# A change to a kernel

A Trainium2 kernel in Tile for eight cores. Each change is traced through the code before it is run; then its result is given, and at the end why.

## The inputs

From the reference program:

~~~python
kernel_name = 'mk_adj_preln_d2_adj_1024_4aee23'
def setup_float32(seed: int = 0):
    np.random.seed(seed)
    _w = jnp.asarray
    def _rec_inputs():
        import jax
        import jax.numpy as jnp
        _gk = jax.random.key(0)
        x = -0.0003929 + 0.9999 * jax.random.normal(jax.random.fold_in(_gk, 1), (32, 512, 1024), jnp.float32)
        _a = jax.random.bernoulli(jax.random.fold_in(_gk, 2), 0.015625, (512, 512))
        _a = jnp.logical_or(_a, jnp.swapaxes(_a, -1, -2))
        _a = jnp.logical_or(_a, jnp.eye(512, dtype=bool))
        _af = _a.astype(jnp.float32)
        _af = _af * jax.random.uniform(jax.random.fold_in(_gk, 3), (512, 512), jnp.float32, 0.05, 0.198159)
        adj = _af
        return x, adj
    x, adj = _rec_inputs()
    def _L0_gnn_setup():
        import jax, jax.numpy as jnp
        import numpy as np
        NEG_SLOPE = 0.01
        key = jax.random.key(0)
        k1, k2, k3, k4, k5 = jax.random.split(key, 5)
        B, C, N, O = (32, 512, 1024, 512)
        x = jax.random.normal(k1, (B, C, N), dtype=jnp.float32)
        wq = jax.random.normal(k2, (C,), dtype=jnp.float32) * (1.0 / np.sqrt(C))
        wk = jax.random.normal(k3, (C,), dtype=jnp.float32) * (1.0 / np.sqrt(C))
        wm = jax.random.normal(k4, (O, C), dtype=jnp.float32) * (1.0 / np.sqrt(C))
        bm = jax.random.normal(k5, (O,), dtype=jnp.float32) * 0.01
        return {'x': x, 'wq': wq, 'wk': wk, 'wm': wm, 'bm': bm}
    _L0_gnn_all = _L0_gnn_setup()
    _L0_gnn_in = {k: v for k, v in _L0_gnn_all.items() if k in ('wq', 'wk', 'bm', )}
    del _L0_gnn_all
    def _L1_gnn_setup():
        import jax, jax.numpy as jnp
        import numpy as np
        DIM = 199
        K_HOP = 3
        def _khop_support(n, k):
            A = np.eye(n, dtype=np.float64)
            idx = np.arange(n)
            A[idx, (idx + 1) % n] = 1.0
            A[(idx + 1) % n, idx] = 1.0
            S = np.linalg.matrix_power(A, k)
            return (S > 0).astype(np.float32)
        key = jax.random.key(0)
        kx, kk = jax.random.split(key)
        batch, n, f = (256, DIM, 1024)
        x = jax.random.normal(kx, (batch, n, f), dtype=jnp.float32)
        support = jnp.asarray(_khop_support(n, K_HOP))
        limit = float(np.sqrt(6.0 / (n + n)))
        kernel = jax.random.uniform(kk, (n, n), minval=-limit, maxval=limit, dtype=jnp.float32)
        bias = jnp.zeros((f,), dtype=jnp.float32)
        return {'x': x, 'support': support, 'kernel': kernel, 'bias': bias}
    _L1_gnn_all = _L1_gnn_setup()
    _L1_gnn_in = {k: v for k, v in _L1_gnn_all.items() if k in ('bias', )}
    del _L1_gnn_all
    return {
        "x": x,
        "adj": adj,
        "L0_gnn_wq": _L0_gnn_in["wq"],
        "L0_gnn_wk": _L0_gnn_in["wk"],
        "L0_gnn_bm": _L0_gnn_in["bm"],
        "L1_gnn_bias": _L1_gnn_in["bias"],
    }
def setup_inputs():
    return {k: jnp.asarray(v).astype(jnp.bfloat16) for k, v in setup_float32(0).items()}
~~~

## The kernel

This version passes the check below.

~~~python
import concourse.bass as bass
from concourse import mybir
from concourse.libnrt import get_dma_mask_from_physical, logical_to_physical_core_id, PhysicalAddress
from concourse.masks import make_identity
BF = mybir.dt.bfloat16
F32 = mybir.dt.float32
AF = mybir.ActivationFunctionType
ALU = mybir.AluOpType
AX = mybir.AxisListType
NB = 4
C = 512
N = 1024
P = 128
KC = C // P
NJ = N // P
HB = 512
EPS = 1e-5
WARM = (8, 4)
FULL = slice(0, N)
PRM = {
    "E1": [[0, 1, 1, 0, 0, 0, 0, 0], [0, 1, 1, 0, 0, 0, 1, 0], [1, 0, 1, 1, 1, 0, 1, 0], [1, 1, 1, 0, 1, 0, 1, 1]],
    "E2": [[1, 1, 0, 0, 1, 1, 0, 1], [0, 0, 1, 0, 1, 0, 0, 0], [1, 1, 0, 1, 0, 1, 0, 1], [1, 1, 0, 1, 1, 0, 1, 0]],
    "UVD": [[0, 0, 1, 0], [0, 1, 0, 1], [1, 0, 0, 0], [0, 0, 0, 1]],
    "HD": [[0, 0, 0, 0], [0, 1, 0, 1], [0, 1, 0, 0], [1, 1, 0, 0]],
    "RA": [[1, 0, 1, 0], [1, 1, 0, 1], [1, 0, 0, 0], [0, 0, 0, 0]],
    "GD": [[1, 0, 0, 0], [0, 0, 0, 0], [0, 0, 0, 0], [0, 0, 0, 0]],
    "T": [49.4, 73.6, 88.3, 131.9],
    "chain": [-78.9, 43.4, 60.8, 76.0],
    "ln1": [[-30.9, -62.8, -55.8, -47.2], [-16.2, 2.6, -15.0, -14.0], [112.3, 25.3, 109.0, 137.0], [200.9, 190.5, 124.3, 176.4]],
    "E": [-70.4, 84.7, 102.6, 59.0],
    "Estep": [7.7, 1.7, 4.9, 4.9],
    "G": [[-3.9, -52.0, 7.0, 22.0], [-49.4, 15.3, 9.2, -0.1], [27.7, 71.2, 80.4, 18.3], [226.3, 231.6, 181.7, 215.5]],
    "psq": [-53.4, -28.7, 77.7, 98.9],
    "l1": [49.3, 81.1, 103.0, 200.6],
    "y": [38.3, -5.9, -68.8, -73.8],
    "ao": [19.3, -31.6, -47.8, -81.7],
    "bias": [115.6, 123.7, -63.0, 15.9],
    "z": [-64.9, -14.1, 3.0, 39.4],
    "W": [15.9, 76.9],
    "enter": -99.0,
    "l1x": 146.0,
    "lo": [[2.1 * c + .5 * (m if c < 3 else (m + 1) % 4) for m in range(4)] for c in range(4)],
    "enters": [36.0, 86.0],
    "TA": [1, 1],
}
def input_shard_spec():
    return {"x": (("core_a", "core_b", "hbm"), None, None)}
def _rank0(arm):
    base = arm.logical - arm.logical % 8
    phys = logical_to_physical_core_id(base, arm.node_id_4, trn_type="TRN2")
    pa = PhysicalAddress.from_phys(phys, node_id=arm.node_id_4)
    return pa, get_dma_mask_from_physical(arm.pa.phys, phys)
def _incs(arm):
    res = {}
    for r in range(1, 8):
        ph = logical_to_physical_core_id(arm.logical + r, arm.node_id_4, trn_type="TRN2")
        res[r] = bin(get_dma_mask_from_physical(ph, arm.pa.phys)).count("1")
    return res
LAT = {"PE": 0.19, "DVE": 0.14, "ACT": 0.14, "POOL": 0.09, "X": 0.0, "N": 0.0}
SAME = {"PE": 0.0, "DVE": 0.13, "ACT": 0.12, "POOL": 0.1, "X": 0.0, "N": 0.0}
class Plan:
    def __init__(self):
        self.ops = []
        self.w = {}
        self.r = {}
    def add(self, eng, dur, due, reads, writes, fn, at=0.0):
        i = len(self.ops)
        deps = set()
        for k in reads:
            if k in self.w:
                deps.add(self.w[k])
        for k in writes:
            if k in self.w:
                deps.add(self.w[k])
            deps.update(self.r.get(k, ()))
        for k in reads:
            self.r.setdefault(k, set()).add(i)
        for k in writes:
            self.w[k] = i
            self.r[k] = set()
        deps.discard(i)
        self.ops.append((eng, dur, due, deps, fn, at, writes))
    def order(self):
        n = len(self.ops)
        users = [[] for _ in range(n)]
        left = [0] * n
        for i, o in enumerate(self.ops):
            left[i] = len(o[3])
            for d in o[3]:
                users[d].append(i)
        ready = {e: {} for e in LAT}
        free = {e: 0.0 for e in LAT}
        start, end = [0.0] * n, [0.0] * n
        def release(i):
            eng, _, _, deps, _, at, _ = self.ops[i]
            t = at
            for d in deps:
                de = self.ops[d][0]
                t = max(t, end[d] + (SAME[eng] if de == eng else LAT[de]))
            ready[eng][i] = t
        for i in range(n):
            if not left[i]:
                release(i)
        out = []
        while True:
            best = None
            for e, q in ready.items():
                if not q:
                    continue
                t = max(free[e], min(q.values()))
                if best is None or t < best[0]:
                    best = (t, e)
            if best is None:
                break
            t, e = best
            q = ready[e]
            i = min((k for k, v in q.items() if v <= t + 1e-9), key=lambda k: (self.ops[k][2], k))
            del q[i]
            start[i] = t
            end[i] = t + self.ops[i][1]
            free[e] = end[i]
            out.append(i)
            for u in users[i]:
                left[u] -= 1
                if not left[u]:
                    release(u)
        assert len(out) == n
        return sorted(out, key=lambda k: (start[k], k)), start, end
class Env:
    pass
def build(v):
    nc = v.nc
    pl = Plan()
    add = pl.add
    def T(b):
        return PRM["T"][b]
    add("X", 0, 0, [], ["adj"], None, 3.2)
    for b in range(NB):
        for c in range(KC):
            add("X", 0, 0, [], [("x", b, c)], None, (1.65, 4.0, 4.8, 5.6)[c] if b == 0 else 7.05 + .8 * (4 * b - 4 + c))
    add("DVE", .1, 0, [], ["warm"], lambda: nc.vector.memset(v.warm[:], 0.0))
    add("DVE", .1, 0, [], ["sel0"], lambda: nc.vector.memset(v.sel[:], 0.0))
    add("DVE", .01, 0, [], ["nhalf"], lambda: nc.vector.memset(v.nhalf[:], -0.5))
    add("DVE", .01, 0, [], ["ones1"], lambda: nc.vector.memset(v.ones1[:], 1.0))
    add("DVE", .05, 0, [], ["onesb"], lambda: nc.vector.memset(v.onesb[:], 1.0))
    add("DVE", .14, 1, [], ["D"], lambda: nc.vector.memset(v.D[:], 0.0))
    add("DVE", .14, 1, [], ["Dz"], lambda: nc.vector.memset(v.Dz[:], 0.0))
    add("DVE", .1, 0, [], ["onesf"], lambda: nc.vector.memset(v.onesf[:], 1.0))
    add("POOL", .4, 0, [], ["ident"], lambda: make_identity(nc, v.ident[:]))
    add("POOL", 1.95, 0, ["sel0"], ["sel"], lambda: nc.gpsimd.affine_select(
        out=v.sel[:], in_=v.sel[:], compare_op=ALU.not_equal, fill=1.0, base=0,
        pattern=[[-1, 2 * NJ], [0, P]], channel_multiplier=1))
    add("POOL", .5, 0, [], ["identf"], lambda: make_identity(nc, v.identf[:]))
    add("DVE", .07, T(0) + 5, [], ["bm"], lambda: nc.vector.tensor_copy(v.bm[:], v.bm16[:]), 6.0)
    add("POOL", 4.0, PRM["W"][1], ["adj"], ["W"], lambda: nc.gpsimd.tensor_tensor(v.W[:], v.adj_sb[:], v.adj_sb[:], op=ALU.mult), PRM["W"][0])
    def warm_up(n, due, reads):
        def f():
            for i in range(n):
                nc.tensor.matmul(v.uc[:, 0:C], v.warm[:, 0:P], v.warm[:], start=i == 0, stop=i == n - 1)
        add("PE", .33 * n, due, ["warm"] + reads, ["uc"], f)
    warm_up(WARM[0], 0, [])
    def transposes():
        for c in range(KC):
            for o in range(KC):
                nc.tensor.transpose(v.pt()[:, c, o * P:(o + 1) * P], v.adj_sb[:, o, c * P:(c + 1) * P], v.ident[:])
    add("PE", .9, 3, ["adj", "ident"], ["A0"], transposes)
    warm_up(WARM[1], 6, ["A0"])
    for g in range(2):
        eng = nc and (nc.scalar.copy if PRM["TA"][g] else nc.vector.tensor_copy)
        add("ACT" if PRM["TA"][g] else "DVE", .9 if PRM["TA"][g] else .6, 4, ["A0"], [("adjT", g)],
            lambda g=g, eng=eng: eng(v.adjT[:, 2 * g:2 * g + 2, :], v.pt()[:, 2 * g:2 * g + 2, :]))
    def ln_scal(key, due, mv, ve, rstd, nmr, st):
        add("DVE", .08, due, [(key, "st", 0), (key, "st", 1)], [(key, "mv")], lambda: nc.vector.bn_aggr(mv, st))
        add("POOL", .175, due, [(key, "mv")], [(key, "ve")], lambda: nc.gpsimd.tensor_scalar(ve, mv[:, 1:2], EPS, None, op0=ALU.add))
        add("POOL", .505, due, [(key, "ve"), "nhalf"], [(key, "rstd")], lambda: nc.gpsimd.tensor_tensor(rstd, ve, v.nhalf[:], op=ALU.pow))
        add("POOL", .235, due, [(key, "mv"), (key, "rstd")], [(key, "nmr")],
            lambda: nc.gpsimd.tensor_scalar(nmr, mv[:, 0:1], rstd, -1.0, op0=ALU.mult, op1=ALU.mult))
    def ln_smalls(key):
        w = v.lnw[:, v.nln(), :]
        return w[:, 12:14], w[:, 14:15], w[:, 15:16], w[:, 16:17], w[:, 0:12].rearrange("p (a b) -> p a b", a=2)
    def normed(key, due, src, dst, rk, wk, rstd, nmr, on_dve):
        r = [rk, (key, "rstd"), (key, "nmr")]
        if on_dve:
            add("DVE", .46, due, r, [(key, "n")], lambda: nc.vector.tensor_scalar(dst, src, rstd, nmr, op0=ALU.mult, op1=ALU.add))
            add("DVE", .34, due, [(key, "n")], [wk], lambda: nc.vector.tensor_scalar(dst, dst, 0.0, None, op0=ALU.max))
        else:
            add("ACT", 1.135, due, r, [wk], lambda: nc.scalar.activation(dst, src, AF.Relu, bias=nmr, scale=rstd))
    def ln1(b, c, due, on_dve=False):
        key = ("ln1", b, c)
        mv, ve, rstd, nmr, st = ln_smalls(key)
        x, h = v.x[b], v.h[b % 2]
        for s in range(2):
            add("DVE", .603, due, [("x", b, c)], [(key, "st", s)], lambda s=s: nc.vector.bn_stats(st[:, s, :], x[:, c, s * HB:(s + 1) * HB]))
        ln_scal(key, due, mv, ve, rstd, nmr, st)
        normed(key, due, x[:, c, :], h[:, c, :], ("x", b, c), ("h", b % 2, c), rstd, nmr, on_dve)
    def psq(b, c, due):
        h = v.h[b % 2]
        def f():
            for j in range(NJ):
                nc.tensor.matmul(v.uc[:, 2 * j:2 * j + 2], h[:, c, j * P:(j + 1) * P], v.wqk[:, :, c],
                                 start=c == 0 and j == 0, stop=c == KC - 1 and j == NJ - 1, skip_group_check=True)
        add("PE", .24, due, [("h", b % 2, c)], ["uc", ("psq", b, c)], f)
    def bcast(D, q0, rk, dst, s, slot, wk, due, on_dve=False):
        pu = v.uc if slot == "uc" else v.uz
        add("PE", .269, due, [rk, "onesb"], [slot],
            lambda: nc.tensor.matmul(pu[:], v.onesb[:], D[:, q0 + 4 * s:q0 + 4 * s + 4, :], start=True, stop=True))
        if on_dve:
            add("DVE", .6, due, [slot], [wk], lambda: nc.vector.tensor_copy(dst[:, s * HB:(s + 1) * HB], pu[:]))
        else:
            add("ACT", .48, due, [slot], [wk], lambda: nc.scalar.copy(dst[:, s * HB:(s + 1) * HB], pu[:]))
    def spread(nr, src, D, rk, wk, due):
        add("DVE", .07 + .53 * nr / 8, due, [rk, "sel"], [wk], lambda: nc.vector.tensor_tensor(
            D[0:nr, 0:nr, :], v.sel[0:nr, 0:nr, :], src.unsqueeze(1).to_broadcast([nr, nr, P]), op=ALU.mult))
    def chain(b, due):
        w = v.chw[:, b, :]
        qk = w[:, 0:16].rearrange("p (j t) -> p j t", t=2)
        m1, qm, t2m, uv, dq, AC = w[:, 16:17], w[:, 17:18], w[:, 18:34], w[:, 34:50], w[:, 50:58], w[:, 58:74].rearrange("p (t j) -> p t j", t=2)
        mx, uvT = v.mx[b], v.uvT[b]
        K = ("ch", b)
        add("DVE", .08, due, ["uc"], [(K, "qk")], lambda: nc.vector.tensor_copy(qk, v.uc[:, 0:16].rearrange("p (j t) -> p j t", t=2)))
        add("DVE", .08, due, [(K, "qk")], [(K, "m1")], lambda: nc.vector.tensor_reduce(m1, qk[:, :, 0], axis=AX.X, op=ALU.max))
        add("PE", .13, due, [(K, "m1"), "identf"], ["uc"], lambda: nc.tensor.transpose(v.uc[0:1, 0:P], m1, v.identf[:]))
        add("DVE", .2, due, ["uc"], [(K, "mx")], lambda: nc.vector.tensor_reduce(mx[:], v.uc[0:1, 0:P], axis=AX.X, op=ALU.max))
        add("PE", .16, due, [(K, "mx"), "onesf"], ["uc"], lambda: nc.tensor.matmul(v.uc[:, 0:1], v.onesf[:], mx[:], start=True, stop=True))
        add("DVE", .07, due, ["uc"], [(K, "qm")], lambda: nc.vector.tensor_copy(qm, v.uc[:, 0:1]))
        add("DVE", .135, due, [(K, "qm"), (K, "qk")], [(K, "ta")], lambda: nc.vector.tensor_scalar(t2m[:, 0:NJ], qk[:, :, 1], qm, 0.0, op0=ALU.add, op1=ALU.min))
        add("DVE", .135, due, [(K, "qm"), (K, "qk")], [(K, "tb")], lambda: nc.vector.tensor_scalar(t2m[:, NJ:], qk[:, :, 1], qm, 0.0, op0=ALU.add, op1=ALU.max))
        add("DVE", .135, due, [(K, "qm"), (K, "qk")], [(K, "dq")], lambda: nc.vector.tensor_scalar(dq, qk[:, :, 0], qm, None, op0=ALU.subtract))
        add("ACT", .1, due, [(K, "ta")], [(K, "u")], lambda: nc.scalar.activation(uv[:, 0:NJ], t2m[:, 0:NJ], AF.Exp, scale=0.99))
        add("ACT", .1, due, [(K, "tb")], [(K, "v")], lambda: nc.scalar.activation(uv[:, NJ:], t2m[:, NJ:], AF.Exp, scale=-0.99))
        add("ACT", .1, due + .01, [(K, "dq")], [("C", b)], lambda: nc.scalar.activation(AC[:, 1, :], dq, AF.Exp, scale=0.01))
        add("ACT", .1, due + .01, [(K, "dq")], [("A", b)], lambda: nc.scalar.activation(AC[:, 0, :], dq, AF.Exp, scale=1.0))
        add("PE", .13, due, [(K, "u"), (K, "v"), "identf"], ["uc"], lambda: nc.tensor.transpose(v.uc[0:2 * NJ, 0:P], uv, v.identf[:]))
        add("DVE", .2, due, ["uc"], [(K, "uvT")], lambda: nc.vector.tensor_copy(uvT[:], v.uc[0:2 * NJ, 0:P]))
        spread(2 * NJ, uvT[:], v.D, (K, "uvT"), "D", due)
        for i in (1, 0):
            for s in range(2):
                bcast(v.D, i * NJ, "D", v.UV[b % 2][i], s, "uz" if b == 0 and s == 1 else "uc", ("UV", b % 2, i, s), due + .02,
                      on_dve=PRM["UVD"][b][(1 - i) * 2 + s])
        v.AC[b] = AC
    def e_chunk(b, j, due):
        AC, (U, V), E = v.AC[b], v.UV[b % 2], v.E[b % 2]
        i = v.ne()
        t1, t2 = v.t1[i % 3], v.t2[i % 3]
        rv = [("UV", b % 2, 1, 0), ("UV", b % 2, 1, 1), ("C", b)]
        ru = [("UV", b % 2, 0, 0), ("UV", b % 2, 0, 1), ("A", b)]
        if PRM["E1"][b][j]:
            add("ACT", 1.04, due, rv, [("t1", i % 3)], lambda: nc.scalar.activation(t1[:], V[:], AF.Copy, scale=AC[:, 1, j:j + 1]))
        else:
            add("DVE", .395, due, rv, [("t1", i % 3)], lambda: nc.vector.tensor_scalar(t1[:], V[:], AC[:, 1, j:j + 1], None, op0=ALU.mult))
        if PRM["E2"][b][j]:
            add("ACT", 1.04, due, ru, [("t2", i % 3)], lambda: nc.scalar.activation(t2[:], U[:], AF.Copy, scale=AC[:, 0, j:j + 1]))
        else:
            add("DVE", .395, due, ru, [("t2", i % 3)], lambda: nc.vector.tensor_scalar(t2[:], U[:], AC[:, 0, j:j + 1], None, op0=ALU.mult))
        add("DVE", .603, due, [("t1", i % 3), ("t2", i % 3)], [("E", b % 2, j)], lambda: nc.vector.tensor_tensor(E[:, j, :], t1[:], t2[:], op=ALU.max))
    def g_mm(b, jj, slot, due, i, c):
        h = v.h[b % 2]
        add("PE", .269, due, [("h", b % 2, c), ("adjT", c // 2)], [(slot, "w"), slot] if (i, c) == (0, 0) else [(slot, "w")],
            lambda: nc.tensor.matmul(v.big(slot)[:, i * C:(i + 1) * C], h[:, c, (2 * jj + i) * P:(2 * jj + i + 1) * P], v.adjT[:, c, :], start=c == 0, stop=c == KC - 1))
    def g_out(b, jj, slot, due):
        GT = v.GT[b % 2]
        dve = PRM["GD"][b][jj]
        add("DVE" if dve else "ACT", 1.135 if dve else .905, due, [(slot, "w"), slot], [("GT", b % 2, jj)],
            lambda: (nc.vector.tensor_copy if dve else nc.scalar.copy)(GT[:, 2 * jj:2 * jj + 2, :], v.big(slot)[:].rearrange("p (a b) -> p a b", a=2)))
    def g_slice(b, jj, slot, due):
        for i in range(2):
            for c in range(KC):
                g_mm(b, jj, slot, due, i, c)
        g_out(b, jj, slot, due)
    def agg(b):
        GT, E, x, psz = v.GT[b % 2], v.E[b % 2], v.x[b], v.uz
        t0 = T(b)
        last = b == NB - 1
        zinv = v.zinv[b % 2]
        zT = v.zT[b]
        def z_mm(j):
            for m in range(NJ):
                nc.tensor.matmul(psz[:, m:m + 1], E[:, j, m * P:(m + 1) * P], v.ones1[:],
                                 start=j == 0 and m == 0, stop=j == NJ - 1 and m == NJ - 1, skip_group_check=True)
        for j in range(NJ):
            add("PE", .16, t0 - 1 + PRM["z"][b] + .1 * j, [("E", b % 2, j), "ones1"], ["uz"], lambda j=j: z_mm(j))
        zc = v.chw[:, b, 74:82]
        add("DVE", .11, t0, ["uz"], [("zc", b)], lambda: nc.vector.reciprocal(zc, v.uz[:, 0:NJ]))
        add("PE", .13, t0, [("zc", b), "identf"], ["uz"], lambda: nc.tensor.transpose(v.uz[0:NJ, 0:P], zc, v.identf[:]))
        add("DVE", .2, t0, ["uz"], [("zT", b)], lambda: nc.vector.tensor_copy(zT[:], v.uz[0:NJ, 0:P]))
        spread(NJ, zT[:], v.Dz, ("zT", b), "Dz", t0)
        for s in range(2):
            bcast(v.Dz, 0, "Dz", zinv, s, "uc" if last and s else "uz", ("zinv", b % 2, s), t0)
        for o in range(KC):
            slot = ("A0", "A1")[o % 2]
            if last:
                slot = ("A0", "A1", "B", "u")[o]
            split = o == KC - 1
            order = [(j, s) for s in range(2) for j in range(NJ)] if split else [(j, s) for j in range(NJ) for s in range(2)]
            for i, (j, s) in enumerate(order):
                due = t0 + 4.2 * o + .26 * i
                def dst(s, slot=slot):
                    if slot == "u":
                        return (v.uc, v.uz)[s][:]
                    return v.big(slot)[:, s * HB:(s + 1) * HB]
                def f(o=o, j=j, s=s, dst=dst):
                    nc.tensor.matmul(dst(s), GT[:, j, o * P:(o + 1) * P], E[:, j, s * HB:(s + 1) * HB], start=j == 0, stop=j == NJ - 1)
                sk = ("uc", "uz")[s] if slot == "u" else slot
                w = [(sk, "w")] if i else [(sk, "w"), sk]
                if slot == "u" and j == 0:
                    w = [(sk, "w"), sk]
                add("PE", .269, due, [("GT", b % 2, j // 2), ("E", b % 2, j)], w, f)
            due = t0 + 4.2 * (o + 1) + PRM["ao"][b]
            t, x1, h2 = v.t[v.nt() % 2], v.x1[o], v.h2[b % 2]
            tk, xk = ("t", id(t)), ("x1", o)
            key = ("ln2", b, o)
            mv, ve, rstd, nmr, st = ln_smalls(key)
            hs = [slice(0, HB), slice(HB, N)] if split else [slice(0, N)]
            for hi, sl in enumerate(hs):
                tks = [(tk, hi)] if split else [(tk, 0), (tk, 1)]
                if slot == "u":
                    src, r = (v.uc, v.uz)[hi], [("uc", "uz")[hi], (("uc", "uz")[hi], "w")]
                    srcf = lambda src=src: src[:]
                else:
                    r = [slot, (slot, "w")]
                    srcf = lambda slot=slot, sl=sl: v.big(slot)[:, sl]
                add("DVE", .6 if split else 1.135, due, r + [("zinv", b % 2, 0), ("zinv", b % 2, 1)], tks,
                    lambda sl=sl, srcf=srcf, t=t: nc.vector.tensor_tensor(t[:, sl], srcf(), zinv[:, sl], op=ALU.mult))
                if PRM["RA"][b][o] and not split:
                    add("ACT", 1.135, due, ["bm"], tks,
                        lambda sl=sl, o=o, t=t: nc.scalar.activation(t[:, sl], t[:, sl], AF.Relu, bias=v.bm[:, o:o + 1], scale=1.0))
                else:
                    add("DVE", .27 if split else .4, due, ["bm"], tks,
                        lambda sl=sl, o=o, t=t: nc.vector.tensor_scalar(t[:, sl], t[:, sl], v.bm[:, o:o + 1], 0.0, op0=ALU.add, op1=ALU.max))
                add("DVE", .34 if split else .603, due, tks + [("x", b, o)], [(xk, hi)],
                    lambda sl=sl, o=o, t=t, x1=x1: nc.vector.tensor_tensor(x1[:, sl], x[:, o, sl], t[:, sl], op=ALU.add))
                for s in range(2):
                    if sl.start <= s * HB < sl.stop:
                        add("DVE", .603, due, [(xk, hi)], [(key, "st", s)],
                            lambda s=s, x1=x1, st=st: nc.vector.bn_stats(st[:, s, :], x1[:, s * HB:(s + 1) * HB]))
            ln_scal(key, due, mv, ve, rstd, nmr, st)
            xks = [(xk, i) for i in range(len(hs))]
            r = xks + [(key, "rstd"), (key, "nmr")]
            add("ACT", 1.135, due, r, [("h2", b % 2, o)],
                lambda o=o, x1=x1, rstd=rstd, nmr=nmr: nc.scalar.activation(h2[:, o, :], x1[:], AF.Relu, bias=nmr, scale=rstd))
            def bias(o=o, x1=x1, xks=xks):
                e = nc.vector if last and o == KC - 1 else nc.gpsimd
                add("DVE" if last and o == KC - 1 else "POOL", .603 if last and o == KC - 1 else 2.07, t0 + 4.2 * o + PRM["bias"][b],
                    xks + ["bias"] + [(("ln2", b, q), "nmr") for q in range(o + 2) if q < KC], [("x", b, o)],
                    lambda: e.tensor_tensor(x[:, o, :], x1[:], v.bias[:], op=ALU.add))
            if o:
                pending()
            pending = bias
        pending()
    def ymap(b, m):
        return KC if (b, m) == (NB - 2, KC - 1) else m
    v.ymap = ymap
    def l1_mm(b, dst, m, c, s, due, reads, writes):
        add("PE", .269, due, [("h2", b % 2, c), "W"] + reads, writes,
            lambda: nc.tensor.matmul(dst(), v.W[:, c, m * P:(m + 1) * P], v.h2[b % 2][:, c, s * HB:(s + 1) * HB], start=c == 0, stop=c == KC - 1))
    def l1(b, ms=range(KC)):
        t0 = PRM["l1"][b]
        x = v.x[b]
        if b < NB - 1:
            for m in ms:
                slot = ("A0", "A1")[m % 2]
                if ymap(b, m) == KC:
                    slot, t0 = "A0", PRM["l1x"] - 2.1 * m
                for c in range(KC):
                    for s in range(2):
                        l1_mm(b, lambda slot=slot, s=s: v.big(slot)[:, s * HB:(s + 1) * HB], m, c, s, t0 + 2.1 * m + .5 * c, [],
                              [(slot, "w"), slot] if (c, s) == (0, 0) else [(slot, "w")])
                y = v.y[ymap(b, m)]
                add("DVE", 1.135, t0 + 2.1 * m + PRM["y"][b], [slot, (slot, "w"), ("x", b, m)], [("y", ymap(b, m))],
                    lambda slot=slot, m=m, y=y: nc.vector.tensor_tensor(y[:], v.big(slot)[:], x[:, m, :], op=ALU.add))
            return
        slots = ("A0", "A1", "B")
        for c in range(KC):
            for m in (3, 0, 1, 2) if c == KC - 1 else range(KC):
                for s in range(2):
                    if m < 3:
                        sk, d = slots[m], lambda m=m, s=s: v.big(slots[m])[:, s * HB:(s + 1) * HB]
                    else:
                        sk, d = ("uc", "uz")[s], lambda s=s: (v.uc, v.uz)[s][:]
                    first = c == 0 and (s == 0 or m == 3)
                    l1_mm(b, d, m, c, s, t0 + PRM["lo"][c][m], [], [(sk, "w"), sk] if first else [(sk, "w")])
                if c == KC - 1:
                    due = t0 + PRM["y"][b] + (0 if m == 3 else m + 1)
                    y = v.y[m]
                    if m < 3:
                        add("DVE", 1.135, due, [sk, (sk, "w"), ("x", b, m)], [("y", m)],
                            lambda m=m, y=y: nc.vector.tensor_tensor(y[:], v.big(slots[m])[:], x[:, m, :], op=ALU.add))
                    else:
                        for s in range(2):
                            sk = ("uc", "uz")[s]
                            add("DVE", .6, due, [sk, (sk, "w"), ("x", b, m)], [("y", m)],
                                lambda m=m, y=y, s=s: nc.vector.tensor_tensor(y[:, s * HB:(s + 1) * HB], (v.uc, v.uz)[s][:], x[:, m, s * HB:(s + 1) * HB], op=ALU.add))
    for c in range(KC):
        ln1(0, c, PRM["ln1"][0][c], PRM["HD"][0][c])
    slots0 = ("B", "A0", "A1")
    for c in range(KC):
        for jj in range(3):
            for i in range(2):
                g_mm(0, jj, slots0[jj], 8 + 1.6 * c, i, c)
        psq(0, c, PRM["psq"][0])
    for jj in range(3):
        g_out(0, jj, slots0[jj], PRM["G"][0][jj])
    chain(0, PRM["chain"][0])
    for c in range(KC):
        ln1(1, c, PRM["ln1"][1][c], PRM["HD"][1][c])
    g_slice(0, 3, "B", PRM["G"][0][3])
    for j in range(NJ):
        e_chunk(0, j, PRM["E"][0] + PRM["Estep"][0] * j)
    for jj in range(4):
        g_slice(1, jj, ("A0", "A1", "B", "A0")[jj], PRM["G"][1][jj])
    for c in range(KC):
        psq(1, c, PRM["psq"][1] + 2 * c)
    add("POOL", .3, 0, [], ["send", "adj"], lambda: v.enter(0), PRM["enters"][0])
    def sends(b, m):
        add("POOL", .7, -99, [("y", ymap(b, m))], ["send"], lambda: v.send(b, m))
        add("N", 4.7, 0, [], ["send"], None)
    for b in range(NB):
        nb = b + 1
        if nb < NB:
            chain(nb, PRM["chain"][nb])
        if b + 2 < NB:
            for c in range(KC):
                ln1(b + 2, c, PRM["ln1"][b + 2][c], PRM["HD"][b + 2][c])
        agg(b)
        if nb < NB:
            for j in range(NJ):
                e_chunk(nb, j, PRM["E"][nb] + PRM["Estep"][nb] * j)
        if b + 2 < NB:
            for jj in range(4):
                g_slice(b + 2, jj, "B", PRM["G"][b + 2][jj])
            for c in range(KC):
                psq(b + 2, c, PRM["psq"][b + 2])
        if b == NB - 1:
            l1(b - 1, [KC - 1])
            sends(b - 1, KC - 1)
        l1(b, range(KC - 1) if b == NB - 2 else range(KC))
        if b == NB - 2:
            add("POOL", .3, PRM["enter"], [], ["send"] + [("E", 0, j) for j in range(NJ)] + [("GT", 0, jj) for jj in range(4)] +
                [("h", i, c) for i in range(2) for c in range(KC)] + [("x", i, c) for i in range(2) for c in range(KC)] +
                [(k, i) for k in ("t1", "t2") for i in range(3)] + [("UV", p, i, q) for p in range(2) for i in range(2) for q in range(2)] +
                [("adjT", 0), ("adjT", 1), "adj"], lambda: v.enter_late())
        if b < NB - 1:
            for m in range(KC - 1 if b == NB - 2 else KC):
                sends(b, m)
        else:
            add("POOL", .7, T(b) + 33, [("y", m) for m in range(KC)], ["send"], lambda b=b: v.send(b))
        if b == 0:
            add("POOL", .3, 0, [], ["send"] + [("x", 0, c) for c in range(KC)], lambda: v.enter(1), PRM["enters"][1])
    return pl
def kernel(tc, ins, outs):
    nc = tc.nc
    x, adj = ins["x"], ins["adj"]
    wq_d, wk_d, bm_d, bias_d = ins["L0_gnn_wq"], ins["L0_gnn_wk"], ins["L0_gnn_bm"], ins["L1_gnn_bias"]
    out = outs[0]
    out_v = out.rearrange("(r b) (m p) n -> b m p r n", r=8, b=NB, m=KC)
    NBD = NB - 2
    stage = [nc.dram_tensor(f"stg{s}", [P, 7, N], BF) for s in range(6)]
    groups = [list(range(8))]
    POOL_SP = [mybir.EngineType.Pool, mybir.EngineType.SP]
    with (
        tc.tile_pool(name="const", bufs=1) as cp,
        tc.tile_pool(name="psum", bufs=1, space=bass.MemoryType.PSUM) as pp,
    ):
        v = Env()
        v.nc = nc
        def sb(name, shape, dt=BF):
            return cp.tile(list(shape), dt, name=name)
        v.x = [sb(f"x{b}", [P, KC, N]) for b in range(NB)]
        v.adj_sb, v.adjT, v.W = sb("adj_sb", [P, KC, C]), sb("adjT", [P, KC, C]), sb("W", [P, KC, C])
        v.wqk, v.bm16, v.bias = sb("wqk", [P, 2, KC]), sb("bm16", [P, KC]), sb("bias", [P, N])
        v.bm = sb("bm", [P, KC], F32)
        v.ident, v.identf = sb("ident", [P, P]), sb("identf", [P, P], F32)
        v.ones1, v.onesf, v.nhalf = sb("ones1", [P, 1]), sb("onesf", [1, P], F32), sb("nhalf", [P, 1], F32)
        v.sel, v.warm = sb("sel", [2 * NJ, 2 * NJ, P]), sb("warm", [P, C])
        v.onesb, v.D, v.Dz = sb("onesb", [P, P]), sb("D", [P, 2 * NJ, P]), sb("Dz", [P, NJ, P])
        v.lnw, v.chw = sb("lnw", [P, 2 * NB * KC, 17], F32), sb("chw", [P, NB, 82], F32)
        v.mx = [sb(f"mx{b}", [1, 1], F32) for b in range(NB)]
        v.uvT = [sb(f"uvT{b}", [2 * NJ, P]) for b in range(NB)]
        v.zT = [sb(f"zT{b}", [NJ, P]) for b in range(NB)]
        v.UV = [[sb(f"UV{b}{i}", [P, N]) for i in range(2)] for b in range(2)]
        v.zinv = [sb(f"zinv{b}", [P, N]) for b in range(2)]
        v.h = [sb(f"h{b}", [P, KC, N]) for b in range(2)]
        v.GT = [sb(f"GT{b}", [P, NJ, C]) for b in range(2)]
        v.E = [sb(f"E{b}", [P, NJ, N]) for b in range(2)]
        v.t = [sb(f"t{i}", [P, N]) for i in range(2)]
        v.t1 = [sb(f"ta{i}", [P, N]) for i in range(3)]
        v.t2 = [sb(f"tb{i}", [P, N]) for i in range(3)]
        v.x1 = [sb(f"x1{i}", [P, N]) for i in range(KC)]
        v.y = [sb(f"y{i}", [P, N]) for i in range(KC + 1)]
        v.h2 = [sb(f"h2{i}", [P, KC, N]) for i in range(2)]
        lz, lz2 = sb("lz", [P, KC, N]), sb("lz2", [P, KC, N])
        v.AC = {}
        cnt = {}
        def counter(k):
            def f():
                cnt[k] = cnt.get(k, -1) + 1
                return cnt[k]
            return f
        v.nln, v.ne, v.nt = counter("ln"), counter("e"), counter("t")
        v.uc = pp.tile([P, HB], F32, name="uc")
        v.uz = pp.tile([P, HB], F32, name="uz")
        lazy = {}
        def big(slot):
            if slot not in lazy:
                lazy[slot] = pp.tile([P, N], F32, name=slot, tag="T" + slot)
            return lazy[slot]
        def pt():
            if "pt" not in lazy:
                lazy["pt"] = pp.tile([P, KC, C], BF, name="pt", tag="TA0")
            return lazy["pt"]
        v.big, v.pt = big, pt
        def load_x(b, c):
            nc.sync.dma_start(out=v.x[b][:, c, :], in_=x[b, c * P:(c + 1) * P, :])
        for c in range(KC):
            load_x(0, c)
            if c == 0:
                nc.sync.dma_start(out=v.adj_sb[:], in_=adj.rearrange("(k p) m -> p k m", p=P))
        nc.sync.dma_start(out=v.wqk[:, 0, :], in_=wq_d.rearrange("(k p) -> p k", p=P))
        nc.sync.dma_start(out=v.wqk[:, 1, :], in_=wk_d.rearrange("(k p) -> p k", p=P))
        nc.sync.dma_start(out=v.bm16[:], in_=bm_d.rearrange("(k p) -> p k", p=P))
        for b in range(1, NB):
            for c in range(KC):
                load_x(b, c)
        nc.sync.dma_start(out=v.bias[:], in_=bias_d.rearrange("(o n) -> o n", o=1).broadcast_to([P, N]))
        le, lx0, lx1, lh0 = v.E[0], v.x[0], v.x[1], v.h[0]
        lg = v.GT[0][:].rearrange("p (a b) c -> p a (b c)", a=KC)
        allr = tuple(range(1, 8))
        half = [w[:].rearrange("p (a b) c -> p a (b c)", a=2) for w in (v.adj_sb, v.adjT)]
        first = [
            [((1, 2, 3, 4), lz[:]), ((5, 6, 7), lz2[:, 0:3, :])],
            [((1,), lz2[:, 3:4, :]), ((2, 3), half[0]), ((4, 5, 6, 7), stage[0][:, 3:7, :])],
            [(allr, stage[1][:])],
            [(allr, stage[2][:])],
        ]
        second = [
            [((1, 2, 3, 4), lz[:]), ((5, 6, 7), lz2[:, 0:3, :])],
            [((1, 2, 3, 4), lx0[:]), ((5,), lz2[:, 3:4, :]), ((6, 7), half[0])],
            [(allr, stage[3][:])],
            [(allr, stage[4][:])],
        ]
        outs01 = [[w[:] for w in stage[:3]] + [lz[:], lz2[:], v.adj_sb[:]],
                  [w[:] for w in stage[3:5]] + [lz[:], lz2[:], lx0[:], v.adj_sb[:]]]
        early = [
            [((r,), stage[5][:, r - 1:r, :]) for r in range(1, 8)],
            [((1, 2, 3, 4), le[:, 0:4, :]), ((5, 6, 7), le[:, 4:7, :])],
            [((1, 2, 3, 4), lx0[:]), ((5, 6, 7), lx1[:, 0:3, :])],
            [((r,), lg[:, r - 1:r, :]) for r in range(1, 5)] + [((r,), lh0[:, r - 5:r - 4, :]) for r in range(5, 8)],
        ]
        one = [w[:].rearrange("p (a n) -> p a n", a=1) for w in v.t1 + v.t2 + v.UV[0] + v.UV[1]]
        slots = [w[:, i:i + 1, :] for w in (lz, lz2, v.h[1]) for i in range(KC)]
        slots += [le[:, 7:8, :], lx1[:, 3:4, :], lh0[:, 3:4, :]] + one + [w[:, i:i + 1, :] for w in half for i in range(2)]
        early = [(m, FULL, row) for m, row in enumerate(early)]
        late = [(m, sl, [((r,), slots[7 * m + r - 1][:, :, sl]) for r in range(1, 8)])
                for m, sl in ((3, slice(0, HB)), (3, slice(HB, N)), (0, FULL), (1, FULL), (2, FULL))]
        land_all = [stage[5][:], le[:], lx0[:], lx1[:], v.GT[0][:], lh0[:], v.h[1][:], lz[:], lz2[:], v.adj_sb[:], v.adjT[:]]
        land_all += [w[:] for w in v.t1 + v.t2 + v.UV[0] + v.UV[1]]
        queue = []
        def due(b, m):
            if b == NB - 2:
                return queue[:3] if m == 2 else queue[3:] if m == 3 else []
            return queue[:1] if m == 2 else queue[1:] if m == 3 else []
        def send_in(cc, b, pieces, sync):
            if pieces[0][0] == 0:
                queue.clear()
            queue.extend(pieces)
            for arm in tc.SwitchCoreId(POOL_SP, n=256):
                rank = arm.logical % 8
                if rank == 0:
                    inc = _incs(arm)
                    first = b < NB - 1 and pieces[0][0] == 0
                    if first:
                        cc.wait_entry_barrier(synchronizes=sync)
                    def own(m, sl):
                        nc.sync.dma_start(out=out_v[b, m, :, 0, sl], in_=v.y[v.ymap(b, m)][:, sl])
                    def theirs(m, sl, run):
                        rs, ap, sem = run
                        cc.wait_inc(sem, sum(inc[r] for r in rs), acquire=[ap])
                        nc.sync.dma_start(out=out_v[b, m, :, rs[0]:rs[-1] + 1, sl], in_=ap)
                    if b < NB - 1:
                        (m, sl, runs), = pieces
                        own(m, sl)
                        for m, sl, runs in due(b, m):
                            for run in runs:
                                theirs(m, sl, run)
                        continue
                    own(*pieces[0][:2])
                    for i, (m, sl, runs) in enumerate(pieces):
                        nxt = [1, 2] if not i else [i + 1] if 1 < i < len(pieces) - 1 else []
                        for k, run in enumerate(runs):
                            if k == 2:
                                for q in nxt:
                                    own(*pieces[q][:2])
                            theirs(m, sl, run)
                else:
                    pa0, mask = _rank0(arm)
                    for m, sl, runs in pieces:
                        for rs, ap, sem in runs:
                            if rank in rs:
                                cc.remote_dma(ap[:, rank - rs[0], :], v.y[v.ymap(b, m)][:, sl], remote_sem=sem, pid=pa0.pnc, routing_id=pa0.rid, dma_engine_mask=mask)
        st = {}
        def enter(b):
            rows = (first, second)[b]
            st["cm"] = tc.collective(replica_groups=groups, shared_outs=outs01[b], sems=sum(len(r) for r in rows), stream=f"sa{b}")
            st["cc"] = st["cm"].__enter__()
            st["sems"] = iter(st["cc"].sems)
        v.enter = enter
        def send(b, m=None):
            if b < NBD:
                rows = (first, second)[b]
                send_in(st["cc"], b, [(m, FULL, [(rs, ap, next(st["sems"])) for rs, ap in rows[m]])], outs01[b])
                if m == KC - 1:
                    st["cm"].__exit__(None, None, None)
                return
            cc, it = st["cc"], st["sems"]
            send_in(cc, b, [(m, sl, [(rs, ap, next(it)) for rs, ap in row]) for m, sl, row in (early[m:m + 1] if b == NBD else late)], land_all)
            if b == NB - 1:
                st["cm"].__exit__(None, None, None)
        def enter_late():
            st["cm"] = tc.collective(replica_groups=groups, shared_outs=land_all, sems=sum(len(r[2]) for r in early + late), stream="sb")
            st["cc"] = st["cm"].__enter__()
            st["sems"] = iter(st["cc"].sems)
        v.enter_late = enter_late
        v.send = send
        pl = build(v)
        order, _, _ = pl.order()
        ET = mybir.EngineType
        with tc.manual_schedule(engines={ET.PE, ET.Pool, ET.DVE, ET.Activation}):
            for i in order:
                fn = pl.ops[i][4]
                if fn is not None:
                    fn()
~~~

## The check

Each version is built for the chip and then run in the instruction-level simulator with its race detector on. The run must end, and the outputs must be finite and agree with the reference within bounds. A version can fail by a data race, a semaphore race, a deadlock, NaN or inf, wrong values, a read of memory that it has not written, or a refusal by the build. The simulator fills memory that was never written with NaN and refuses most reads of bytes that still belong to an earlier tile. Tile gives a tile its slot at its first write; tiles of one tag take their slots in the order in which the code first writes them, while other ready work may be reordered; a deadlock over slots is found when the kernel is built.

## Change 1, to the kernel above

~~~diff
--- before.py
+++ after.py
@@ -454,7 +454,7 @@
     out = outs[0]
     out_v = out.rearrange("(r b) (m p) n -> b m p r n", r=8, b=NB, m=KC)
     NBD = NB - 2
-    stage = [nc.dram_tensor(f"stg{s}", [P, 7, N], BF) for s in range(6)]
+    stage = [nc.dram_tensor(f"stg{s}", [P, 7, N], BF) for s in range(5)]
     groups = [list(range(8))]
     POOL_SP = [mybir.EngineType.Pool, mybir.EngineType.SP]
     with (
@@ -488,7 +488,7 @@
         v.x1 = [sb(f"x1{i}", [P, N]) for i in range(KC)]
         v.y = [sb(f"y{i}", [P, N]) for i in range(KC + 1)]
         v.h2 = [sb(f"h2{i}", [P, KC, N]) for i in range(2)]
-        lz, lz2 = sb("lz", [P, KC, N]), sb("lz2", [P, KC, N])
+        lz, lz2, lz3 = sb("lz", [P, KC, N]), sb("lz2", [P, KC, N]), sb("lz3", [P, 7, N])
         v.AC = {}
         cnt = {}
         def counter(k):
@@ -541,7 +541,7 @@
         outs01 = [[w[:] for w in stage[:3]] + [lz[:], lz2[:], v.adj_sb[:]],
                   [w[:] for w in stage[3:5]] + [lz[:], lz2[:], lx0[:], v.adj_sb[:]]]
         early = [
-            [((r,), stage[5][:, r - 1:r, :]) for r in range(1, 8)],
+            [((r,), lz3[:, r - 1:r, :]) for r in range(1, 8)],
             [((1, 2, 3, 4), le[:, 0:4, :]), ((5, 6, 7), le[:, 4:7, :])],
             [((1, 2, 3, 4), lx0[:]), ((5, 6, 7), lx1[:, 0:3, :])],
             [((r,), lg[:, r - 1:r, :]) for r in range(1, 5)] + [((r,), lh0[:, r - 5:r - 4, :]) for r in range(5, 8)],
@@ -552,7 +552,7 @@
         early = [(m, FULL, row) for m, row in enumerate(early)]
         late = [(m, sl, [((r,), slots[7 * m + r - 1][:, :, sl]) for r in range(1, 8)])
                 for m, sl in ((3, slice(0, HB)), (3, slice(HB, N)), (0, FULL), (1, FULL), (2, FULL))]
-        land_all = [stage[5][:], le[:], lx0[:], lx1[:], v.GT[0][:], lh0[:], v.h[1][:], lz[:], lz2[:], v.adj_sb[:], v.adjT[:]]
+        land_all = [lz3[:], le[:], lx0[:], lx1[:], v.GT[0][:], lh0[:], v.h[1][:], lz[:], lz2[:], v.adj_sb[:], v.adjT[:]]
         land_all += [w[:] for w in v.t1 + v.t2 + v.UV[0] + v.UV[1]]
         queue = []
         def due(b, m):
~~~

### Trace

1. The diff, in order.
   - `range(6)` becomes `range(5)`: DRAM tensor `stg5` goes, and `stage[0..4]` stay.
   - `lz3 = sb("lz3", [P, 7, N])` is added: a new bf16 SBUF tile in pool `const`, bufs=1.
   - `early[0]` lands in `lz3[:, r - 1:r, :]` instead of `stage[5]`.
   - `land_all[0]` becomes `lz3[:]`.
   - No semaphore, PSUM tag or loop bound changes.

2. Is any `stage[5]` left behind? `first` uses `stage[0]`, `[1]`, `[2]`; `second` uses `stage[3]`, `[4]`. `outs01` slices `stage[:3]` and `stage[3:5]`, which give 3 and 2 entries. With five tensors every index is in range, so no index error arises.

3. Are the shapes right? For r=1 the view is `lz3[:, 0:1, :]`, for r=4 `3:4`, for r=7 `6:7`, the last of seven rows. The sender uses `ap[:, rank - rs[0], :]` with `rs=(r,)`, index 0, so [128, 1024], matching `v.y[0][:, FULL]`. The reader copies [128, 1, 1024] to `out_v[b, m, :, r:r+1, sl]`. The shapes agree.

4. Who writes `lz3` before it is read? Only the remote DMAs of ranks 1 to 7, for b=2, m=0. Rank 0 reads after `cc.wait_inc(sem, sum(inc[r] ...), acquire=[ap])`, with one semaphore per r, since `sems=sum(len(r[2]) ...)` still counts seven in that row. The read in `theirs` follows that wait.

5. Could an earlier tenant's bytes be overwritten? `lz3` is not in `first`, `second` or `slots`, and no compute line names it. `slots` draws on `lz, lz2, v.h[1]`, and so on. The landing is exclusive to `early[0]`, and the collective is told of it through `land_all`. That race question closes.

6. Does the new tile fit? `stage[5]` took DRAM; `lz3` takes 7*1024*2 = 14336 bytes on every partition. The pool has bufs=1 and distinct names, so every tile keeps its own bytes. Sum per partition:
   - x 32768; adj_sb, adjT, W 12288: 45056.
   - wqk 16, bm16 8, bias 2048, bm 16: 47144.
   - ident 256, identf 512, ones1 2, onesf 512, nhalf 4: 48430.
   - sel 4096, warm 1024, onesb 256, D 4096, Dz 2048: 59950.
   - lnw 32*17*4 = 2176, chw 4*82*4 = 1312, mx 16: 63454.
   - uvT 1024, zT 1024, UV 8192, zinv 4096: 77790.
   - h 16384, GT 16384, E 32768: 143326.
   - t 4096, t1 6144, t2 6144, x1 8192, y 10240: 178142.
   - h2 16384, lz and lz2 16384: 210910.

7. Padding to 32 bytes per partition adds 16 (wqk), 24 (bm16), 16 (bm), 30 (ones1), 28 (nhalf) and 4*28 = 112 (mx): 226 in all. The version before the change needs 211136 bytes.

8. What is the limit? The Trainium skill, on SBUF, gives 224 KiB active per partition, less 16 KiB kept for DMA-descriptor scratch, so about 208 KiB, or 212992 bytes. The earlier version fits with 1856 bytes to spare. After the change the need is 211136 + 14336 = 225472, over by 12480 bytes.

9. Could something absorb that? 225472 is below the raw 229376, so only use of the scratch bytes would let it fit; the skill counts those as reserved. No tile was removed or shrunk in exchange, and no two `sb` tiles share a name. Late slot assignment does not help either: `v.x`, `v.E`, `v.h`, `lz` and `lz2` all belong to one pool open until the end, and the late landing reuses many of them while `lz3` is live.

10. Weighing: indices, shapes, semaphore counts and the ownership of `lz3` all close. The space total does not, and it is met while the kernel is built, before any instruction runs, on every schedule. The residual doubt is whether the 16 KiB scratch is held back here; a passing total just under 208 KiB is consistent with that limit. The forecast is a refusal by the build for lack of SBUF space.

Verdict before the run: the build refuses it (chance of passing: 7 in 100).

### Result

The version was refused by the build.

~~~text
ValueError: Not enough space for pool "const" with 220.1875 kb per partition, max_allocated=0 in MemoryType.SB. There was 207.8740234375 kb per partition left
Pool allocated at kernel.py:521
~~~

## Trying a fix

Steps 6 to 9 found this: the message's 220.1875 kb for pool "const" is their 225472 bytes. Its 207.874 kb left is about 212863, slightly below step 8's limit, so roughly 12609 bytes must go. Removing `x1` and landing three rows in dead tiles keeps `early[0]` in SBUF.

~~~diff
--- before.py
+++ after.py
@@ -307,5 +307,5 @@
                 add("PE", .269, due, [("GT", b % 2, j // 2), ("E", b % 2, j)], w, f)
             due = t0 + 4.2 * (o + 1) + PRM["ao"][b]
-            t, x1, h2 = v.t[v.nt() % 2], v.x1[o], v.h2[b % 2]
+            t, x1, h2 = v.t[v.nt() % 2], x[:, o, :], v.h2[b % 2]
             tk, xk = ("t", id(t)), ("x1", o)
             key = ("ln2", b, o)
@@ -336,12 +336,12 @@
             ln_scal(key, due, mv, ve, rstd, nmr, st)
             xks = [(xk, i) for i in range(len(hs))]
-            r = xks + [(key, "rstd"), (key, "nmr")]
+            r = xks + [(key, "rstd"), (key, "nmr"), ("x", b, o)]
             add("ACT", 1.135, due, r, [("h2", b % 2, o)],
-                lambda o=o, x1=x1, rstd=rstd, nmr=nmr: nc.scalar.activation(h2[:, o, :], x1[:], AF.Relu, bias=nmr, scale=rstd))
+                lambda o=o, x1=x1, rstd=rstd, nmr=nmr: nc.scalar.activation(h2[:, o, :], x1, AF.Relu, bias=nmr, scale=rstd))
             def bias(o=o, x1=x1, xks=xks):
                 e = nc.vector if last and o == KC - 1 else nc.gpsimd
                 add("DVE" if last and o == KC - 1 else "POOL", .603 if last and o == KC - 1 else 2.07, t0 + 4.2 * o + PRM["bias"][b],
                     xks + ["bias"] + [(("ln2", b, q), "nmr") for q in range(o + 2) if q < KC], [("x", b, o)],
-                    lambda: e.tensor_tensor(x[:, o, :], x1[:], v.bias[:], op=ALU.add))
+                    lambda: e.tensor_tensor(x[:, o, :], x1, v.bias[:], op=ALU.add))
             if o:
                 pending()
@@ -439,5 +439,5 @@
                 [("h", i, c) for i in range(2) for c in range(KC)] + [("x", i, c) for i in range(2) for c in range(KC)] +
                 [(k, i) for k in ("t1", "t2") for i in range(3)] + [("UV", p, i, q) for p in range(2) for i in range(2) for q in range(2)] +
-                [("adjT", 0), ("adjT", 1), "adj"], lambda: v.enter_late())
+                [("adjT", 0), ("adjT", 1), "adj", "D"], lambda: v.enter_late())
         if b < NB - 1:
             for m in range(KC - 1 if b == NB - 2 else KC):
@@ -486,8 +486,7 @@
         v.t1 = [sb(f"ta{i}", [P, N]) for i in range(3)]
         v.t2 = [sb(f"tb{i}", [P, N]) for i in range(3)]
-        v.x1 = [sb(f"x1{i}", [P, N]) for i in range(KC)]
         v.y = [sb(f"y{i}", [P, N]) for i in range(KC + 1)]
         v.h2 = [sb(f"h2{i}", [P, KC, N]) for i in range(2)]
-        lz, lz2, lz3 = sb("lz", [P, KC, N]), sb("lz2", [P, KC, N]), sb("lz3", [P, 7, N])
+        lz, lz2, lz3 = sb("lz", [P, KC, N]), sb("lz2", [P, KC, N]), sb("lz3", [P, KC, N])
         v.AC = {}
         cnt = {}
@@ -541,6 +540,7 @@
         outs01 = [[w[:] for w in stage[:3]] + [lz[:], lz2[:], v.adj_sb[:]],
                   [w[:] for w in stage[3:5]] + [lz[:], lz2[:], lx0[:], v.adj_sb[:]]]
+        ld = v.D[:].rearrange("p (a b) c -> p a (b c)", a=2)
         early = [
-            [((r,), lz3[:, r - 1:r, :]) for r in range(1, 8)],
+            [((r,), lz3[:, r - 1:r, :]) for r in range(1, 5)] + [((r,), ld[:, r - 5:r - 4, :]) for r in (5, 6)] + [((7,), half[1][:, 1:2, :])],
             [((1, 2, 3, 4), le[:, 0:4, :]), ((5, 6, 7), le[:, 4:7, :])],
             [((1, 2, 3, 4), lx0[:]), ((5, 6, 7), lx1[:, 0:3, :])],
@@ -554,5 +554,5 @@
                 for m, sl in ((3, slice(0, HB)), (3, slice(HB, N)), (0, FULL), (1, FULL), (2, FULL))]
         land_all = [lz3[:], le[:], lx0[:], lx1[:], v.GT[0][:], lh0[:], v.h[1][:], lz[:], lz2[:], v.adj_sb[:], v.adjT[:]]
-        land_all += [w[:] for w in v.t1 + v.t2 + v.UV[0] + v.UV[1]]
+        land_all += [w[:] for w in v.t1 + v.t2 + v.UV[0] + v.UV[1] + [v.D]]
         queue = []
         def due(b, m):
~~~

Removing `x1` frees 8192 bytes and a four-row `lz3` costs 8192, so the pool returns to 211136, which fits. `D` is dead after `chain(3)`, and the last half of `adjT` is `slots[28]`, beyond the late maximum of 27. The bias now waits for the `h2` read of `x`. The risks are the changed order, in-place slices and the new landing in `D`; seven runs and seven semaphores remain. Chance of passing: 84 in 100.

The patched version passed the check.

The run confirms that the pool fits and that the patched landings pass; the patched version was not run on a chip. The patch cures the fault for the check. It gives up three of the seven rows of `lz3` and the private `x1` copies: the bias write to `x` must now wait for the `h2` activation. No run tested the landings in `D` and `adjT`, or the added keys, alone.

## Why change 1 failed

Rule, from the message: all tiles of pool `const` must fit together in the bytes per partition that are left for it. The Trainium skill's SBUF page gives nearly the same limit. Every `sb` call makes its own tile, with a distinct name, in a pool with `bufs=1`, so no two share bytes. Before the change the seven rows lay in `stage[5]`, a `nc.dram_tensor`, which took no SBUF; that kept the pool within its limit.

On a chip. The build refuses this version, so no program exists and nothing reaches a chip.

The trace in hindsight. The forecast before the change was run was right. Steps 6 to 8 decided it, and their sum is the pool's need to the byte.

Step 8 is false in "or 212992 bytes", "1856 bytes to spare" and "over by 12480 bytes". The message leaves 212863 bytes, so the spare was 1727 and the excess is 12609.

The doubt in step 10, whether the scratch is held back here, is settled: the limit lies near 208 KiB, not 224. Step 2 holds in the patched version too, which passed with five DRAM tensors. Steps 3 to 5 agree with the printed code, but no run tested the seven-row `lz3`.

To carry over. When a new SBUF tile is added to a pool with `bufs=1` and distinct names, for instance because a landing buffer moves there from a DRAM tensor, add up every tile of the pool with padding and compare with the roughly 208 KiB per partition that the Trainium skill gives. A buffer that is already dead by then can take the data only if the new use is ordered after its last users.
